# A change to a kernel

A Trainium2 kernel in raw Bass. Each change is traced through the code before it is run; then its result is given, and at the end why.

## The inputs

From the reference program:

~~~python
kernel_name = 'mk_flamingo_gated_d1_seqx_r2_0164e8'
~~~

The reference program's inputs, by name, type and shape:

~~~text
x: float32 [4, 2048, 512]
ctx_768: float32 [4, 77, 384]
g_xattn: float32 [1]
g_ffn: float32 [1]
L0_xattn_Wq: float32 [512, 1024]
L0_xattn_Wk: float32 [384, 1024]
L0_xattn_Wv: float32 [384, 1024]
L0_xattn_Wo: float32 [1024, 512]
L0_xattn_bo: float32 [512]
L0_ffn_W: float32 [8, 512, 512]
L0_ffn_b: float32 [8, 512]
L0_ffn_logits: float32 [8]
L0_ffn_u: float32 [8]
~~~

## The kernel

This version passes the check below. Parts that the changes do not touch are left out, as marked.

~~~python
from contextlib import ExitStack
import concourse.bass as bass
from concourse import mybir
ALU = mybir.AluOpType
ACT = mybir.ActivationFunctionType
AX = mybir.AxisListType
F32 = mybir.dt.float32
F16 = mybir.dt.float16
U32 = mybir.dt.uint32
P = 128
HEADS = 16
DH = 64
# ... lines 13 to 15 left out
PROB_BITS = 14
WF_BITS = 13
FLOOR = 1e-15
def flamingo_layer(nc, x, ctx_in, g_xattn, g_ffn, wq, wk, wv, wo, bo, ffn_w, ffn_b, logits, u, out):
    B, SQ, D = x.shape
    _, J, CD = ctx_in.shape
    ID = HEADS * DH
    HJ = HEADS * J
    NOPS = ffn_w.shape[0]
    KT = D // P
    CT = CD // P
    HP = ID // P
    BJ = B * J
    NQ = SQ // P
    NC = -(-HJ // P)
    PW = 2 * J
    BODY = (NC - 1) * P
    TAIL = HJ - BODY
    TH = TAIL // 2
    LOW = NC * P
    KEYS = 2 * NC * P
# ... lines 37 to 39 left out
    BANKS = [(h, min(h + HB, HEADS)) for h in range(0, HEADS, HB)]
# ... lines 41 to 44 left out
    with ExitStack() as stack:
        def sb(name, shape, dt=F32):
            return stack.enter_context(nc.sbuf_tensor(name, shape, dt))
        def sem(name):
            return stack.enter_context(nc.semaphore(name))
        class Carve:
            def __init__(self, base):
                self.base, self.at = base, 0
            def take(self, words):
                self.at += words
                return self.base[:, self.at - words:self.at]
        A_WORDS = B * HJ
        SLOT_WORDS = B * KEYS // 2
        assert HP * D <= A_WORDS
        fold_area = sb("fold_area", [P, (KT - 1) * SLOT_WORDS + A_WORDS])
        def folded(k):
            return fold_area[:, k * SLOT_WORDS:k * SLOT_WORDS + A_WORDS].bitcast(F16).rearrange("p (s b n) -> p s b n", s=2, b=B)
        a_split = [folded(k) for k in range(KT)]
# ... lines 63 to 75 stand in the diff
        slots = [slot(t) for t in range(KT)]
        vw_area = sb("vw_area", [P, KT * SLOT_WORDS])
        vw = vw_area[:, :].bitcast(F16).rearrange("p (t b c n) -> p t b c n", t=KT, b=B, n=P)
        c = Carve(vw_area)
        wv_raw = c.take(CT * ID).rearrange("p (k n) -> p k n", k=CT)
        ctx_raw = c.take(B * CD)[0:J, :].rearrange("p (b n) -> p b n", b=B)
        assert c.at <= SLOT_WORDS
        c.at = SLOT_WORDS
        wf_raw = c.take(KT * D).rearrange("p (k n) -> p k n", k=KT)
        c.at = 2 * SLOT_WORDS
        wk_raw = c.take(CT * ID).rearrange("p (k n) -> p k n", k=CT)
        ctxT = c.take(CT * BJ).rearrange("p (k n) -> p k n", k=CT)
        v_stage = [c.take(2 * BJ).rearrange("p (e n) -> p e n", e=2)]
        assert c.at <= 3 * SLOT_WORDS
        c.at = 3 * SLOT_WORDS
        wq_raw = c.take(KT * ID).rearrange("p (k n) -> p k n", k=KT)
        v_stage.append(c.take(2 * BJ).rearrange("p (e n) -> p e n", e=2))
        assert c.at <= 4 * SLOT_WORDS
        early = sb("early", [P, 8 * D])
        c = Carve(early)
        xs = c.take(D).bitcast(F16).rearrange("p (s n) -> p s n", s=2)
# ... lines 97 to 107 stand in the diff
        kT = c.take(HP * BJ).rearrange("p (h n) -> p h n", h=HP)
        wqT = c.take(HP * D).rearrange("p (h n) -> p h n", h=HP)
        c = Carve(late)
        x2s = c.take(D).bitcast(F16).rearrange("p (s n) -> p s n", s=2)
        probs = c.take(HJ)
        ps = c.take(KEYS // 2).bitcast(F16)
        pT = c.take(KEYS // 2).bitcast(F16).rearrange("p (c n) -> p c n", n=P)
# ... lines 115 to 123 left out
        VV, WO, KK, WQ, WF = range(5)
        FROM = [0, 6, 9, 14, 17]
        PARTS = [5, 2, 4, 2, 1]
        amax, top, pow2, rcp = red[:, 20:25], red[:, 25:30], red[:, 30:35], red[:, 35:40]
        scale_v, scale_q, scale_f, back_o = red[:, 40:41], red[:, 41:42], red[:, 42:43], red[:, 43:44]
# ... lines 129 to 136 left out
        bn1, mv1, rstd1, ve1 = stats[:, 0:6], stats[:, 6:8], stats[:, 8:9], stats[:, 9:10]
        bn2, mv2, rstd2, ve2 = stats[:, 12:18], stats[:, 18:20], stats[:, 20:21], stats[:, 21:22]
        mx, sums = stats[:, 24:40], stats[:, 40:56]
# ... lines 140 to 148 stand in the diff
        v_done, v_copied, v_scaled, v_scaled_end = sem("v_done"), sem("v_copied"), sem("v_scaled"), sem("v_scaled_end")
        k_done, k_copied = sem("k_done"), sem("k_copied")
# ... lines 151 to 157 stand in the diff
        v_staged, v_stage_hi, v_stage_lo = sem("v_staged"), sem("v_stage_hi"), sem("v_stage_lo")
        k_staged, k_stage_hi, k_stage_lo = sem("k_staged"), sem("k_stage_hi"), sem("k_stage_lo")
        vw_turned = [sem(f"vw_turned{t}") for t in range(KT)]
        pick_step, idx_ready, gate_ready = sem("pick_step"), sem("idx_ready"), sem("gate_ready")
        exp_scale_ready, o_scale_ready, f_scale_ready, bias_ready = (
            sem("exp_scale_ready"), sem("o_scale_ready"), sem("f_scale_ready"), sem("bias_ready"))
        x_loaded = [sem(f"x_loaded{r}") for r in range(B)]
        turn_due = sem("turn_due")
        out_stored = [sem(f"out_stored{r}") for r in range(2)]
        x_stats, x_var, ve1_ready, x_rstd, xn_ready, res_ready = (
            sem("x_stats"), sem("x_var"), sem("ve1_ready"), sem("x_rstd"), sem("xn_ready"), sem("res_ready"))
        x_hi, x_lo, xT_turned = sem("x_hi"), sem("x_lo"), sem("xT_turned")
        s_done, mx_ready, shifted, exp_done = sem("s_done"), sem("mx_ready"), sem("shifted"), sem("exp_done")
        sum_ready, rsum_ready, p_ready, p_hi, p_lo, pT_turned, pad_zeroed = (
            sem("sum_ready"), sem("rsum_ready"), sem("p_ready"), sem("p_hi"), sem("p_lo"), sem("pT_turned"), sem("pad_zeroed"))
        p_tail, pT_parts = sem("p_tail"), [sem(f"pT_part{i}") for i in range(3)]
        o_done, x2_ready, x2_stats, x2_var, ve2_ready, x2_rstd, x2n_ready, x2b_ready = (
            sem("o_done"), sem("x2_ready"), sem("x2_stats"), sem("x2_var"), sem("ve2_ready"), sem("x2_rstd"), sem("x2n_ready"), sem("x2b_ready"))
        x2_hi, x2_lo, x2T_turned, x2T_high, f_done, out_ready = (
            sem("x2_hi"), sem("x2_lo"), sem("x2T_turned"), sem("x2T_high"), sem("f_done"), sem("out_ready"))
# ... lines 178 to 190 left out
        def is_first(q, b):
            return isinstance(q, int) and (q, b) == (0, 0)
# ... lines 193 to 210 left out
        def steps(eng, step):
            for n in range(FIRST):
                step(*tile(0, 0, n))
            with eng.Fori(FIRST // B, FIRST // B + LOOPS) as q:
                for n in range(B):
                    step(*tile(q, FIRST % B, n))
            for n in range(FIRST + LOOPS * B, NT + 3):
                step(*tile(0, 0, n))
# ... lines 219 to 237 stand in the diff
            return pair_at(value_place(u))
        def key_bank(v):
            return pair_at(key_place(v))
        def query_bank(n):
            return pair_at(query_place(n))
# ... lines 243 to 261 stand in the diff
            return stage.rearrange("p e (b j) -> p e b j", b=B)
        def pair_of_heads(cols):
            return cols.rearrange("p b (e j) -> p e b j", e=2)
        def one_bank(first, e, start, stop):
            return banks[:, first + e, 0:BJ].rearrange("p (b j) -> p b j", b=B)[:, :, start:stop]
        LAST_LOWS = [(0, 0, BODY - (HP - 1) * PW, LOW), (0, BODY - (HP - 1) * PW, J, TAIL),
                     (1, 0, BODY + TH - (HJ - J), TAIL), (1, BODY + TH - (HJ - J), J, LOW + TAIL - TH)]
        def low(lo, value, scale, hi):
# ... lines 270 to 279 stand in the diff
            for n in range(2):
                cols = slice(n * ID // 2, (n + 1) * ID // 2)
                sp.dma_start(wk_raw[:, :, cols], wk.rearrange("(k p) n -> p k n", p=P)[:, :, cols]).then_inc(wk_loaded[n], 16)
            sp.wait_ge(idx_ready, 1)
            op = sp.value_load(pick_idx[0:1, 0:1], min_val=0, max_val=NOPS - 1)
            sp.dma_start(wf_raw, ffn_w[bass.ds(op, 1), :, :].rearrange("o (k p) n -> p (o k) n", p=P)).then_inc(wf_loaded, 16)
# ... lines 286 to 293 stand in the diff
            def turn_x(q1, b1):
                due(x_lo, nth(q1, b1) + 1)
                if positive(q1, b1, 2):
# ... lines 297 to 299 left out
            def load_x(ql, bl):
                sp.wait_ge(res_ready, nth(ql, bl) - 3)
                sp.dma_start(xin[:, bl, :], x[bl, bass.ds(ql * P, P), :]).then_inc(x_loaded[bl], 16)
            def turn_values(t, start=0, stop=B):
                sp.wait_ge(pads_set, KT)
                sp.wait_ge(vwT_tail, t + 1)
                sp.wait_ge(vwT_lo, lows_after((t + 1) * HP - 1))
                sp.wait_ge(v_stage_lo, staged_before((t + 1) * HP))
                if t == 0:
                    sp.wait_ge(v_done, HP)
                    sp.wait_ge(ctxT_done, B)
                if t == 1:
                    sp.wait_ge(parts_ready[WF], 1)
                if t >= 2:
                    sp.wait_ge(v_stage_lo, staged_before(UNITS))
                    sp.wait_ge(k_done, HP)
                if t == 3:
# ... lines 317 to 333 stand in the diff
                q3, b3 = tile(q, b, -3)
                ql, bl = tile(q, b, 3)
                def store():
                    store_at(q3, b3)
                def store_at(q3, b3):
                    sp.wait_ge(out_ready, nth(q3, b3) + 1)
                    sp.dma_start(out[b3, bass.ds(q3 * P, P), :], outb[:, b3 % 2, :]).then_inc(out_stored[b3 % 2], 16)
# ... lines 341 to 363 left out
                if valid(q):
# ... lines 365 to 370 left out
                    for piece in early:
                        for s, half_ready in enumerate((p_hi, p_lo)):
                            due(half_ready, pieces_done(q, b, piece))
                            sp.dma_start_transpose(turned[:, s * NC:s * NC + EARLY, :],
                                                   ps[:, s * LOW:s * LOW + EARLY * P]).then_inc(pT_parts[s], 16)
                    due(p_tail, nth(q, b) + 1)
                    if early:
                        sp.dma_start_transpose(turned[:, EARLY:NC, :], ps[:, EARLY * P:LOW]).then_inc(pT_parts[2], 16)
# ... lines 379 to 384 stand in the diff
            for r in range(2):
                sp.wait_ge(out_stored[r], 16 * (NT // 2))
        @block.gpsimd
        def _(pool):
# ... lines 389 to 392 left out
            pool.dma_start(gate_in[:, 0:1], g_xattn.rearrange("(a n) -> a n", a=1).to_broadcast([P, 1])).then_inc(gates_loaded, 16)
            pool.dma_start(gate_in[:, 1:2], g_ffn.rearrange("(a n) -> a n", a=1).to_broadcast([P, 1])).then_inc(gates_loaded, 16)
# ... lines 395 to 403 left out
            def residual(q1, b1):
                if positive(q1, b1, 4):
                    pool.wait_ge(out_ready, nth(q1, b1) - 3)
                nc.gpsimd.tensor_tensor(res[:, b1, :], xin[:, b1, :], bias[:, 0, :], ALU.add).then_inc(res_ready, 1)
# ... lines 408 to 414 stand in the diff
                nc.gpsimd.tensor_copy(hi, value).then_inc(v_stage_hi, 1)
# ... lines 416 to 424 stand in the diff
                pool.wait_ge(k_staged, n + 1)
                nc.gpsimd.tensor_copy(hi, value).then_inc(k_stage_hi, 1)
                pool.wait_ge(k_stage_hi, n + 1)
                nc.gpsimd.tensor_tensor(lo, value, hi, ALU.subtract).then_inc(k_stage_lo, 1)
            for n in range(staged_before(UNITS)):
                staged_value(n)
# ... lines 431 to 437 stand in the diff
            def weights_low():
                pool.wait_ge(wf_hi, 1)
                for k in range(KT):
                    nc.gpsimd.tensor_tensor(wf_split[:, 1, k, :], wf_again[:, k, :], wf_split[:, 0, k, :], ALU.subtract).then_inc(wf_lo, 1)
                pool.wait_ge(wf_lo, KT)
            def step(q, b):
# ... lines 444 to 462 left out
                if valid(q2):
                    pool.wait_ge(x2_lo if is_last(q2, b2) else x2n_ready, nth(q2, b2) + 1)
                    nc.gpsimd.tensor_tensor(res[:, b2, :], res[:, b2, :], bias[:, 1, :], ALU.add).then_inc(x2b_ready, 1)
# ... lines 466 to 472 stand in the diff
                               banks[:, b, 0:CT * J].rearrange("p (k n) -> p k n", k=CT)).then_inc(ctxT_copied, 1)
            act.wait_ge(small_loaded, 32)
            act.wait_ge(pick_step, 2)
# ... lines 476 to 480 left out
            nc.scalar.activation(pick[0:1, 48:56], pick[0:1, 40:48], ACT.Ln, scale=-1.0).then_inc(pick_step, 1)
            act.wait_ge(gates_loaded, 32)
            nc.scalar.activation(gates, gate_in, ACT.Tanh).then_inc(gate_ready, 1)
            def x_high(q1, b1):
                act.wait_ge(xn_ready, nth(q1, b1) + 1)
                if positive(q1, b1, 1):
                    act.wait_ge(xT_turned, nth(q1, b1, 16))
                nc.scalar.activation(xs[:, 0, :], xn, ACT.Copy, scale=2.0 ** XN_BITS).then_inc(x_hi, 1)
            for h0, h1 in V_GROUPS:
                act.wait_ge(v_done, h1)
                nc.scalar.copy(vT[:, h0:h1, :], banks[:, h0:h1, 0:BJ]).then_inc(v_copied, 1)
            def copy_k(h):
                act.wait_ge(k_done, h + 2)
# ... lines 494 to 500 stand in the diff
            copy_k(0)
            def value_high(t, h):
                u = t * HP + h
                act.wait_ge(vwT_done, 2 * (u + 1))
                if staged(u):
                    n = staged_before(u)
                    if n >= 2:
                        act.wait_ge(v_stage_lo, n - 1)
                    nc.scalar.copy(v_stage[n % 2], banks[:, value_bank(u):value_bank(u) + 2, 0:BJ]).then_inc(v_staged, 1)
                else:
                    nc.scalar.copy(pair_of_heads(slots[t][:, :, h * PW:(h + 1) * PW]), pair_banks(value_bank(u))).then_inc(vwT_hi, 1)
            for t in range(KT):
# ... lines 513 to 546 stand in the diff
            def step(q, b):
                q1, b1 = tile(q, b, 1)
                q2, b2 = tile(q, b, -2)
                if valid(q2):
# ... lines 551 to 553 left out
                    nc.scalar.activation(x2s[:, 0, :], x2n, ACT.Copy, scale=2.0 ** XN_BITS).then_inc(x2_hi, 1)
# ... lines 555 to 559 left out
                if valid(q):
# ... lines 561 to 565 left out
                    act.wait_ge(p_hi, pieces_done(q, b, last))
# ... lines 567 to 580 left out
            def exponentials(q, b, k):
                cols = slice(BANKS[k][0] * J, BANKS[k][1] * J)
                act.wait_ge(shifted, nth(q, b, NB) + k + 1)
                nc.scalar.activation(probs[:, cols], probs[:, cols], ACT.Exp, scale=exp_scale).then_inc(exp_done, 1)
            def probs_high(q, b, piece):
                h0, h1 = heads_of(piece)
# ... lines 587 to 594 left out
                nc.scalar.activation(ps[:, h0 * J:h1 * J], probs[:, h0 * J:h1 * J], ACT.Copy,
                                     scale=2.0 ** PROB_BITS).then_inc(p_hi, 1)
            steps(act, step)
        @block.vector
        def _(dve):
# ... lines 600 to 617 left out
            def power_of_two(m, bank, at=0):
                dve.wait_ge(amax_spread[m], 1)
                nc.vector.reduce_max(top[:, m:m + 1], banks[:, bank, at:at + P], AX.X).then_inc(pow_step[m], 1)
                dve.wait_ge(pow_step[m], 1)
                nc.vector.tensor_scalar(pow2[:, m:m + 1].bitcast(U32), top[:, m:m + 1].bitcast(U32), 0x7F800000, None,
                                        ALU.bitwise_and).then_inc(pow_step[m], 1)
                dve.wait_ge(pow_step[m], 2)
                nc.vector.reciprocal(rcp[:, m:m + 1], pow2[:, m:m + 1]).then_inc(pow_step[m], 1)
# ... lines 626 to 630 left out
            def x_normalized(q1, b1):
                dve.wait_ge(x_rstd, nth(q1, b1) + 1)
                nc.vector.tensor_scalar(xn, xin[:, b1, :], mv1[:, 0:1], rstd1, ALU.subtract, ALU.mult).then_inc(xn_ready, 1)
            def x_low(q1, b1):
                dve.wait_ge(x_hi, nth(q1, b1) + 1)
                low(xs[:, 1, :], xn, 2.0 ** XN_BITS, xs[:, 0, :]).then_inc(x_lo, 1)
# ... lines 637 to 657 left out
            nc.vector.scalar_tensor_tensor(out=scale_v, in0=rcp[:, VV:VV + 1], scalar=2.0 ** FOLD_BITS, in1=rcp[:, WO:WO + 1],
                                           op0=ALU.mult, op1=ALU.mult).then_inc(scale_v_ready, 1)
            dve.wait_ge(scale_v_ready, 1)
            for h0, h1 in ((0, 1), (1, 2), (2, 5)):
                nc.vector.tensor_scalar(vT[:, h0:h1, :], vT[:, h0:h1, :], scale_v, None, ALU.mult).then_inc(v_scaled, 1)
            def value_low(t, h):
# ... lines 664 to 667 left out
                dve.wait_ge(vwT_hi, highs_after(u))
                if h < HP - 1:
                    cols = slice(h * PW, (h + 1) * PW)
                    nc.vector.tensor_tensor(pair_of_heads(slots[t][:, :, LOW + h * PW:LOW + (h + 1) * PW]), pair_banks(first),
                                            pair_of_heads(slots[t][:, :, cols]), ALU.subtract).then_inc(vwT_lo, 1)
                else:
                    for e, start, stop, beyond in LAST_LOWS:
                        key = (HEADS - 2 + e) * J
                        nc.vector.tensor_tensor(slots[t][:, :, key + beyond + start:key + beyond + stop], one_bank(first, e, start, stop),
                                                slots[t][:, :, key + start:key + stop], ALU.subtract).then_inc(vwT_lo, 1)
            for t in range(KT):
# ... lines 679 to 739 stand in the diff
                                           in1=pow2[:, WQ:WQ + 1], op0=ALU.mult, op1=ALU.mult).then_inc(exp_scale_ready, 1)
            nc.vector.scalar_tensor_tensor(out=back_o, in0=pow2[:, VV:VV + 1], scalar=back * 2.0 ** -PROB_BITS,
                                           in1=pow2[:, WO:WO + 1], op0=ALU.mult, op1=ALU.mult).then_inc(o_scale_ready, 1)
            dve.wait_ge(gate_ready, 1)
            nc.vector.scalar_tensor_tensor(out=f_scale, in0=pow2[:, WF:WF + 1], scalar=2.0 ** (-WF_BITS - XN_BITS),
                                           in1=gates[:, 1:2], op0=ALU.mult, op1=ALU.mult).then_inc(f_scale_ready, 1)
            dve.wait_ge(o_scale_ready, 1)
            nc.vector.tensor_tensor(o_scale, back_o, gates[:, 0:1], ALU.mult).then_inc(o_scale_ready, 1)
# ... lines 748 to 750 left out
            def step(q, b):
# ... lines 752 to 755 left out
                def maxima(k):
                    h0, h1 = BANKS[k]
                    dve.wait_ge(s_done, nth(q, b, NB) + k + 1)
                    nc.vector.reduce_max(mx[:, h0:h1], by_head(s_ps[b % 2][:, k, 0:(h1 - h0) * J]), AX.X).then_inc(mx_ready, 1)
                def shift(k):
                    h0, h1 = BANKS[k]
# ... lines 762 to 764 left out
                def softmax(piece):
                    h0, h1 = heads_of(piece)
# ... lines 767 to 775 left out
                def probs_low(piece):
                    h0, h1 = heads_of(piece)
# ... lines 778 to 852 left out
        def _(pe):
            def split_products(ps, lhs, rhs, first, last):
                for n, (l, r) in enumerate(((0, 0), (0, 1), (1, 0))):
                    mm = nc.tensor.matmul(ps, lhs(l), rhs(r), start=first and n == 0, stop=last and n == 2)
                return mm
            def spread(m, bank, at=0):
                pe.wait_ge(amax_ready[m], 1)
                nc.tensor.transpose(banks[:, bank, at:at + P], amax[:, m:m + 1].to_broadcast([P, P]), ident[:, :]).then_inc(amax_spread[m], 1)
            def keep_running(count):
                for _ in range(count):
# ... lines 863 to 878 stand in the diff
                for k in range(CT):
                    mm = nc.tensor.matmul(banks[:, h, 0:BJ], wv_raw[:, k, h * P:(h + 1) * P], ctxT[:, k, :],
                                          start=k == 0, stop=k == CT - 1)
                mm.then_inc(v_done, 1)
            def keys_of(h):
                if h % (HP // 2) == 0:
                    pe.wait_ge(wk_loaded[h // (HP // 2)], 16)
                for k in range(CT):
                    mm = nc.tensor.matmul(banks[:, k_bank(h), 0:BJ], wk_raw[:, k, h * P:(h + 1) * P], ctxT[:, k, :],
                                          start=k == 0, stop=k == CT - 1)
                mm.then_inc(k_done, 1)
            pe.wait_ge(v_copied, 3)
            keys_of(0)
# ... lines 892 to 897 stand in the diff
                for h in (2 * n, 2 * n + 1):
                    for k in range(KT):
                        mm = nc.tensor.transpose(banks[:, query_bank(n) + h % 2, k * P:(k + 1) * P],
                                                 wq_raw[:, k, h * P:(h + 1) * P], ident[:, :])
                    mm.then_inc(wqT_done, 1)
            def value_bank_free(u):
                if staged(u):
                    pe.wait_ge(v_staged, staged_before(u) + 1)
                else:
                    pe.wait_ge(vwT_lo, lows_after(u))
# ... lines 908 to 936 stand in the diff
                    nc.tensor.matmul(banks[:, first + e, 0:BJ], weights[rows, h, t * P:(t + 1) * P], data[rows, h, :],
                                     start=True, stop=True).then_inc(done, 1)
            for t in range(KT):
                for h in range(HP):
                    u = t * HP + h
                    taken_before(value_place(u))
                    if u < 3:
                        pe.wait_ge(v_scaled, u + 1)
                    if u == 0:
                        pe.wait_ge(pow_step[WO], 1)
                    if u == 1:
                        pe.wait_ge(pow_step[VV], 1)
                    if u == 3:
                        pe.wait_ge(k_copied, 1)
# ... lines 951 to 988 stand in the diff
                    if positive(q, b, 2):
                        pe.wait_ge(shifted, nth(q, b, len(BANKS)) + n + 1 - 2 * len(BANKS))
                    elif is_first(q, b):
# ... lines 992 to 1076 left out
~~~

## The check

Each version is built for the chip and then run in the instruction-level simulator with its race detector on. The run must end, and the outputs must be finite and agree with the reference within bounds. A version can fail by a data race, a semaphore race, a deadlock, NaN or inf, wrong values, a read of memory that it has not written, or a refusal by the build. The simulator fills memory that was never written with NaN and refuses most reads of bytes that still belong to an earlier tile. The race detector takes semaphore waits and drains, with what follows from them, as order. Queue order serves between TensorE's matmuls and transposes, except in the row-tile case below; on another engine it does not order a compute instruction's write after an earlier compute instruction's read, whatever the distance. It also counts as data races, when nothing orders them, two engines on one PSUM bank and 32-partition quadrant, reads included; two matmuls from different row tiles of one tiling mode into one bank and quadrant; and two Pool instructions in which different Q7 cores both read or both write the same 16 partitions, the cores being counted from each operand's start partition. A wait on an engine's compute instruction covers its earlier compute instructions. Most reads of SBUF or PSUM bytes last written under another tensor's name are refused, padding included.

## Change 1, to the kernel above

~~~diff
--- before.py
+++ after.py
@@ -63,13 +63,14 @@
         wo_raw = fold_area[:, (KT - 1) * SLOT_WORDS:(KT - 1) * SLOT_WORDS + HP * D].rearrange("p (h n) -> p h n", h=HP)
         last_slot = sb("last_slot", [P, SLOT_WORDS])
         c = Carve(last_slot)
+        bias = c.take(2 * D).rearrange("p (k n) -> p k n", k=2)
         res = c.take(4 * D).rearrange("p (r n) -> p r n", r=4)
         outb = c.take(2 * D).rearrange("p (r n) -> p r n", r=2)
-        bias = c.take(2 * D).rearrange("p (k n) -> p k n", k=2)
         x2T = c.take(D).bitcast(F16).rearrange("p (s k n) -> p s k n", s=2, k=KT)
         x2n = c.take(D)
         assert c.at <= SLOT_WORDS
-        wf_again = last_slot[:, 2 * D:6 * D].rearrange("p (k n) -> p k n", k=KT)
+        assert 2 * D <= KEYS // 2
+        wf_again = last_slot[:, 4 * D:8 * D].rearrange("p (k n) -> p k n", k=KT)
         def slot(t):
             words = last_slot[:, :] if t == KT - 1 else fold_area[:, t * SLOT_WORDS:(t + 1) * SLOT_WORDS]
             return words.bitcast(F16).rearrange("p (b n) -> p b n", b=B)
@@ -97,11 +98,11 @@
         xin = c.take(4 * D).rearrange("p (r n) -> p r n", r=4)
         xT = c.take(2 * D).bitcast(F16).rearrange("p (r s k n) -> p r s k n", r=2, s=2, k=KT)
         xn = c.take(D)
+        c.at = 2 * D
+        vT = c.take(HP * BJ).rearrange("p (h n) -> p h n", h=HP)
+        assert c.at <= 7 * D
         c.at = 3 * D
-        vT = c.take(HP * BJ).rearrange("p (h n) -> p h n", h=HP)
-        assert c.at <= 8 * D
-        c.at = 3 * D
-        k_stage = c.take(2 * BJ).rearrange("p (e n) -> p e n", e=2)
+        k_stage = [c.take(2 * BJ).rearrange("p (e n) -> p e n", e=2), v_stage[1]]
         assert c.at <= 5 * D
         late = sb("late", [P, HP * D + HP * BJ])
         c = Carve(late)
@@ -140,9 +141,11 @@
         banks = stack.enter_context(nc.psum_tensor("banks", [P, 8, 512], F32))
         s_ps = [banks[:, 0:3, :], banks[:, 5:8, :]]
         o_ps, f_ps = banks[:, 3, :], banks[:, 4, :]
-        ctx_loaded, wf_loaded, small_loaded, gates_loaded, bias_loaded, wf_reloaded = (
-            sem("ctx_loaded"), sem("wf_loaded"), sem("small_loaded"), sem("gates_loaded"), sem("bias_loaded"), sem("wf_reloaded"))
-        wv_loaded, wo_loaded, wq_loaded, wk_loaded = ([sem(f"{w}_loaded{n}") for n in range(2)] for w in ("wv", "wo", "wq", "wk"))
+        wf_loaded, small_loaded, gates_loaded, bias_loaded, wf_reloaded = (
+            sem("wf_loaded"), sem("small_loaded"), sem("gates_loaded"), sem("bias_loaded"), sem("wf_reloaded"))
+        wo_loaded, wq_loaded, wk_loaded = ([sem(f"{w}_loaded{n}") for n in range(2)] for w in ("wo", "wq", "wk"))
+        ctx_loaded = [sem(f"ctx_loaded{b}") for b in range(B)]
+        wv_loaded = [sem(f"wv_loaded{n}") for n in range(3)]
         ident_zero, ident_ready, floor_set, consts_set, pads_set = (
             sem("ident_zero"), sem("ident_ready"), sem("floor_set"), sem("consts_set"), sem("pads_set"))
         ctxT_done, ctxT_copied = sem("ctxT_done"), sem("ctxT_copied")
@@ -151,7 +154,7 @@
         parts_ready, amax_ready, amax_spread, pow_step = (
             [sem(f"{w}{m}") for m in range(5)] for w in ("parts_ready", "amax_ready", "amax_spread", "pow_step"))
         scale_v_ready, scale_q_ready, scale_f_ready = sem("scale_v_ready"), sem("scale_q_ready"), sem("scale_f_ready")
-        wqT_done, wqT_copied, k_scaled = sem("wqT_done"), sem("wqT_copied"), [sem(f"k_scaled{n}") for n in range(2)]
+        wqT_done, wqT_copied = sem("wqT_done"), sem("wqT_copied")
         wf_scaled, wf_hi, wf_lo = sem("wf_scaled"), sem("wf_hi"), sem("wf_lo")
         a_done, a_hi, a_lo = sem("a_done"), sem("a_hi"), sem("a_lo")
         vwT_done, vwT_hi, vwT_tail, vwT_lo = sem("vwT_done"), sem("vwT_hi"), sem("vwT_tail"), sem("vwT_lo")
@@ -219,19 +222,24 @@
         UNITS = KT * HP
         ROUND = [0, 4, 6, 2]
         LOWS = 4
-        SPREAD_AT = 512 - P
-        STAGED_EACH = 5
-        VISITS = [7, 12, 17, 22]
+        STAGED_EACH = 4
+        PROJECTED_AFTER = [7, 10, 13]
+        SPREAD_AFTER = 18
+        TURNED_AFTER = 24
+        V_PIECES = [(0, 2), (2, 4), (4, 8)]
         V_GROUPS = [(0, 2), (2, 4), (4, 6), (6, 7), (7, 8)]
         K_ORDER = [KT - 1, *range(KT - 1)]
+        OTHERS = len(PROJECTED_AFTER) + 1 + HP // 2
         def value_place(u):
-            return u + 2 * sum(u > w for w in VISITS)
+            return u + sum(u > w for w in PROJECTED_AFTER) + 3 * (u > SPREAD_AFTER) + 2 * (u > TURNED_AFTER)
+        def project_place(n):
+            return value_place(PROJECTED_AFTER[n]) + 1
+        def spread_place():
+            return value_place(SPREAD_AFTER) + 1
         def query_place(n):
-            return value_place(VISITS[n]) + 1
-        def project_place(n):
-            return query_place(n) + 1
+            return spread_place() + 1 + n if n < 2 else value_place(TURNED_AFTER) + n - 1
         def key_place(v):
-            return UNITS + 2 * len(VISITS) + v
+            return UNITS + OTHERS + v
         def pair_at(place):
             return ROUND[place % len(ROUND)]
         def value_bank(u):
@@ -243,19 +251,13 @@
         def k_bank(h):
             return 2 + h if h < 2 else pair_at(project_place(h // 2 - 1)) + h % 2
         def staged(u):
-            return u % STAGED_EACH == 4
+            return u % STAGED_EACH == 1
         def staged_before(u):
-            return u // STAGED_EACH
+            return (u + 2) // STAGED_EACH
         def highs_after(u):
             return u + 1 - staged_before(u + 1)
         def lows_after(u):
             return highs_after(u) + (u + 1) // HP * (LOWS - 1)
-        def key_staged(v):
-            return v % STAGED_EACH == 3
-        def key_staged_before(v):
-            return (v + 1) // STAGED_EACH
-        def key_highs_after(v):
-            return v + 1 - key_staged_before(v + 1)
         def pair_banks(first):
             return banks[:, first:first + 2, 0:BJ].rearrange("p e (b j) -> p e b j", b=B)
         def pair_of_stage(stage):
@@ -270,10 +272,13 @@
             return nc.vector.scalar_tensor_tensor(out=lo, in0=value, scalar=scale, in1=hi, op0=ALU.mult, op1=ALU.subtract)
         @block.sync
         def _(sp):
-            sp.dma_start(ctx_raw, ctx_in.rearrange("b j d -> j b d")).then_inc(ctx_loaded, 16)
+            for b in range(B):
+                sp.dma_start(ctx_raw[:, b, :], ctx_in[b, :, :]).then_inc(ctx_loaded[b], 16)
+            for n, (h0, h1) in enumerate(V_PIECES):
+                cols = slice(h0 * P, h1 * P)
+                sp.dma_start(wv_raw[:, :, cols], wv.rearrange("(k p) n -> p k n", p=P)[:, :, cols]).then_inc(wv_loaded[n], 16)
             sp.dma_start(pick[0:1, 0:NOPS], logits.rearrange("(a n) -> a n", a=1)).then_inc(small_loaded, 16)
             sp.dma_start(pick[0:1, 8:8 + NOPS], u.rearrange("(a n) -> a n", a=1)).then_inc(small_loaded, 16)
-            sp.dma_start(wv_raw[:, :, ID // 2:ID], wv.rearrange("(k p) n -> p k n", p=P)[:, :, ID // 2:ID]).then_inc(wv_loaded[1], 16)
             for n in range(2):
                 rows = slice(n * HP // 2, (n + 1) * HP // 2)
                 sp.dma_start(wo_raw[:, rows, :], wo.rearrange("(h p) n -> p h n", p=P)[:, rows, :]).then_inc(wo_loaded[n], 16)
@@ -286,8 +291,7 @@
             for n in range(2):
                 rows = slice(n * KT // 2, (n + 1) * KT // 2)
                 sp.dma_start(wq_raw[:, rows, :], wq.rearrange("(k p) n -> p k n", p=P)[:, rows, :]).then_inc(wq_loaded[n], 16)
-            for r in range(2):
-                sp.dma_start(xin[:, r, :], x[r, 0:P, :]).then_inc(x_loaded[r], 16)
+            sp.dma_start(xin[:, 0, :], x[0, 0:P, :]).then_inc(x_loaded[0], 16)
             def due(semaphore, count):
                 sp.wait_ge(semaphore, count)
                 sp.sem_inc(turn_due, 1)
@@ -317,17 +321,22 @@
                     sp.wait_ge(wqT_done, HP)
                     sp.wait_ge(parts_ready[WQ], 2)
                 for b in range(start, stop):
+                    if t == KT - 1 and b == B - 1:
+                        sp.wait_ge(k_stage_lo, staged_before(UNITS))
                     sp.dma_start_transpose(vw[:, t, b, :, :], slots[t][:, b, :]).then_inc(vw_turned[t], 16)
             for t in range(KT - 1):
                 turn_values(t)
+            sp.wait_ge(vwT_done, 2 * UNITS)
             turn_x(0, 0)
             turn_values(KT - 1, 0, B // 2)
             turn_x(0, 1)
-            turn_values(KT - 1, B // 2, B)
-            sp.wait_ge(vw_turned[KT - 1], 16 * B)
+            sp.wait_ge(vw_turned[KT - 1], 16 * B // 2)
             sp.dma_start(bias[:, 0, :], bo.rearrange("(a n) -> a n", a=1).to_broadcast([P, D])).then_inc(bias_loaded, 16)
             sp.dma_start(bias[:, 1, :], ffn_b[bass.ds(op, 1), :].to_broadcast([P, D])).then_inc(bias_loaded, 16)
-            sp.dma_start(wf_again, ffn_w[bass.ds(op, 1), :, :].rearrange("o (k p) n -> p (o k) n", p=P)).then_inc(wf_reloaded, 16)
+            turn_values(KT - 1, B // 2, B)
+            def load_wf():
+                sp.wait_ge(vw_turned[KT - 1], 16 * B)
+                sp.dma_start(wf_again, ffn_w[bass.ds(op, 1), :, :].rearrange("o (k p) n -> p (o k) n", p=P)).then_inc(wf_reloaded, 16)
             def step(q, b):
                 q1, b1 = tile(q, b, 1)
                 q2, b2 = tile(q, b, -2)
@@ -379,6 +388,8 @@
                     due(p_lo, pieces_done(q, b, last))
                     start = NC + EARLY if early else 0
                     sp.dma_start_transpose(turned[:, start:, :], ps[:, start * P:]).then_inc(pT_turned, 16)
+                if is_first(q, b):
+                    load_wf()
                 if is_last(q, b):
                     store()
             steps(sp, step)
@@ -408,7 +419,7 @@
             for t in range(KT):
                 nc.gpsimd.memset(slots[t].rearrange("p b (s n) -> p (b s) n", s=2)[:, :, BODY + TAIL + TH:LOW], 0.0).then_inc(pads_set, 1)
             def staged_value(n):
-                t, h = divmod(n * STAGED_EACH + 4, HP)
+                t, h = divmod(n * STAGED_EACH + 1, HP)
                 value = pair_of_stage(v_stage[n % 2])
                 hi, lo = (pair_of_heads(slots[t][:, :, at + h * PW:at + (h + 1) * PW]) for at in (0, LOW))
                 pool.wait_ge(v_staged, n + 1)
@@ -416,9 +427,9 @@
                 pool.wait_ge(v_stage_hi, n + 1)
                 nc.gpsimd.tensor_tensor(lo, value, hi, ALU.subtract).then_inc(v_stage_lo, 1)
             def staged_key(n):
-                turn, h = divmod(n * STAGED_EACH + 3, HP)
+                turn, h = divmod(n * STAGED_EACH + 1, HP)
                 k = K_ORDER[turn]
-                value = pair_of_stage(k_stage)
+                value = pair_of_stage(k_stage[n % 2])
                 hi, lo = (pair_of_heads(a_split[k][:, s, :, h * PW:(h + 1) * PW]) for s in range(2))
                 if k < KT - 1:
                     pool.wait_ge(vw_turned[k], 16 * B)
@@ -431,7 +442,7 @@
                 if n == 4:
                     x_scale(0, 0)
             x_scale(0, 1)
-            for n in range(key_staged_before(UNITS)):
+            for n in range(staged_before(UNITS)):
                 staged_key(n)
             pool.wait_ge(a_done, 2 * UNITS)
             nc.gpsimd.memset(ps.rearrange("p (s n) -> p s n", s=2)[:, :, BODY + TAIL + TH:LOW], 0.0).then_inc(pad_zeroed, 1)
@@ -466,7 +477,6 @@
             steps(pool, step)
         @block.scalar
         def _(act):
-            act.dma_start(wv_raw[:, :, 0:ID // 2], wv.rearrange("(k p) n -> p k n", p=P)[:, :, 0:ID // 2]).then_inc(wv_loaded[0], 16)
             for b in range(B):
                 act.wait_ge(ctxT_done, b + 1)
                 nc.scalar.copy(ctxT[:, :, b * J:(b + 1) * J],
@@ -494,7 +504,9 @@
                 nc.scalar.copy(kT[:, h:h + 2, :], banks[:, k_bank(h):k_bank(h) + 2, 0:BJ]).then_inc(k_copied, 1)
             def copy_q(n):
                 act.wait_ge(wqT_done, 2 * n + 2)
-                nc.scalar.copy(wqT[:, 2 * n:2 * n + 2, :], banks[:, query_bank(n):query_bank(n) + 2, :]).then_inc(wqT_copied, 1)
+                act.wait_ge(scale_q_ready, 1)
+                nc.scalar.activation(wqT[:, 2 * n:2 * n + 2, :], banks[:, query_bank(n):query_bank(n) + 2, :], ACT.Copy,
+                                     scale=scale_q).then_inc(wqT_copied, 1)
             act.wait_ge(scale_v_ready, 1)
             act.wait_ge(v_copied, len(V_GROUPS))
             nc.scalar.activation(vT[:, 5:HP, :], vT[:, 5:HP, :], ACT.Copy, scale=scale_v).then_inc(v_scaled_end, 1)
@@ -513,34 +525,36 @@
                 for h in range(HP):
                     value_high(t, h)
                     u = t * HP + h
-                    if u in VISITS:
-                        n = VISITS.index(u)
-                        copy_q(n)
-                        if n < len(VISITS) - 1:
-                            copy_k(2 * n + 2)
-                    if u == VISITS[3] + 3:
-                        act.wait_ge(scale_q_ready, 1)
-                        nc.scalar.activation(kT[:, 0:HP // 2, :], kT[:, 0:HP // 2, :], ACT.Copy, scale=scale_q).then_inc(k_scaled[0], 1)
-                act.wait_ge(vwT_hi, highs_after((t + 1) * HP - 1))
-                nc.scalar.copy(slots[t][:, :, LOW + BODY:LOW + BODY + TAIL], slots[t][:, :, BODY:HJ]).then_inc(vwT_tail, 1)
+                    if h == HP - 1:
+                        act.wait_ge(vwT_hi, highs_after(u))
+                        nc.scalar.copy(slots[t][:, :, LOW + BODY:LOW + BODY + TAIL], slots[t][:, :, BODY:HJ]).then_inc(vwT_tail, 1)
+                    if u in PROJECTED_AFTER:
+                        copy_k(2 * PROJECTED_AFTER.index(u) + 2)
+                    if u in (SPREAD_AFTER + 1, SPREAD_AFTER + 2):
+                        copy_q(u - SPREAD_AFTER - 1)
+                    if u == TURNED_AFTER:
+                        x_high(0, 0)
+                        copy_q(2)
+                        copy_q(3)
+            act.dma_start(xin[:, 1, :], x[1, 0:P, :]).then_inc(x_loaded[1], 16)
             for turn, k in enumerate(K_ORDER):
                 if k < KT - 1:
                     act.wait_ge(vw_turned[k], 16 * B)
                 for h in range(HP):
                     v = turn * HP + h
                     act.wait_ge(a_done, 2 * (v + 1))
-                    if key_staged(v):
-                        n = key_staged_before(v)
-                        if n:
-                            act.wait_ge(k_stage_lo, n)
-                        nc.scalar.copy(k_stage, banks[:, key_bank(v):key_bank(v) + 2, 0:BJ]).then_inc(k_staged, 1)
+                    if staged(v):
+                        n = staged_before(v)
+                        if n == 0:
+                            act.wait_ge(v_stage_lo, staged_before(UNITS))
+                        if n >= 2:
+                            act.wait_ge(k_stage_lo, n - 1)
+                        nc.scalar.copy(k_stage[n % 2], banks[:, key_bank(v):key_bank(v) + 2, 0:BJ]).then_inc(k_staged, 1)
                     else:
                         nc.scalar.copy(pair_of_heads(a_split[k][:, 0, :, h * PW:(h + 1) * PW]), pair_banks(key_bank(v))).then_inc(a_hi, 1)
-                    if v == 1:
-                        x_high(0, 0)
-                    if v == 20:
+                    if v == 22:
                         x_high(0, 1)
-            act.wait_ge(k_stage_lo, key_staged_before(UNITS))
+            act.wait_ge(k_stage_lo, staged_before(UNITS))
             for r in range(2, B):
                 act.dma_start(xin[:, r, :], x[r, 0:P, :]).then_inc(x_loaded[r], 16)
             act.wait_ge(exp_scale_ready, 1)
@@ -679,61 +693,56 @@
                 for h in range(HP):
                     value_low(t, h)
                     u = t * HP + h
-                    if u == VISITS[0]:
+                    if u == PROJECTED_AFTER[0]:
                         dve.wait_ge(wf_loaded, 16)
                         part(WF, 0, wf_raw)
                         largest(WF)
                         key_part(0)
-                    if u in VISITS[1:3]:
-                        n = VISITS.index(u)
+                    if u in PROJECTED_AFTER[1:]:
+                        n = PROJECTED_AFTER.index(u)
                         dve.wait_ge(wq_loaded[n - 1], 16)
                         part(WQ, n - 1, wq_raw[:, (n - 1) * KT // 2:n * KT // 2, :])
                         key_part(n)
-                    if u == VISITS[1] + 1:
-                        dve.wait_ge(k_copied, 3)
-                        power_of_two(WF, k_bank(4), SPREAD_AT)
-                        dve.wait_ge(pow_step[WF], 3)
-                        nc.vector.tensor_scalar(scale_f, rcp[:, WF:WF + 1], 2.0 ** WF_BITS, None, ALU.mult).then_inc(scale_f_ready, 1)
-                    if u == VISITS[2]:
+                    if u == PROJECTED_AFTER[2] + 1:
                         largest(WQ)
-                    if u == VISITS[2] + 2:
                         key_part(3)
                         largest(KK)
-                    if u == VISITS[3]:
+                    if u == PROJECTED_AFTER[2] + 3:
                         x_moments(0, 0)
                         dve.wait_ge(x_stats, 1)
                         x_variance()
-                    if u == VISITS[3] + 1:
-                        power_of_two(KK, pair_at(project_place(3)))
-                        power_of_two(WQ, pair_at(project_place(3)) + 1)
+                    if u == SPREAD_AFTER:
+                        power_of_two(KK, pair_at(spread_place()))
+                        power_of_two(WQ, pair_at(spread_place()) + 1)
                         dve.wait_ge(pow_step[KK], 3)
                         dve.wait_ge(pow_step[WQ], 3)
                         nc.vector.scalar_tensor_tensor(out=scale_q, in0=rcp[:, KK:KK + 1], scalar=2.0 ** FOLD_BITS, in1=rcp[:, WQ:WQ + 1],
                                                        op0=ALU.mult, op1=ALU.mult).then_inc(scale_q_ready, 1)
-                        dve.wait_ge(scale_q_ready, 1)
-                    if u == VISITS[3] + 4:
-                        nc.vector.tensor_scalar(kT[:, HP // 2:HP, :], kT[:, HP // 2:HP, :], scale_q, None, ALU.mult).then_inc(k_scaled[1], 1)
+                        power_of_two(WF, pair_at(spread_place()), P)
+                    if u == TURNED_AFTER - 1:
+                        x_normalized(0, 0)
+                    if u == TURNED_AFTER + 1:
+                        x_low(0, 0)
+            dve.wait_ge(pow_step[WF], 3)
+            nc.vector.tensor_scalar(scale_f, rcp[:, WF:WF + 1], 2.0 ** WF_BITS, None, ALU.mult).then_inc(scale_f_ready, 1)
             for turn, k in enumerate(K_ORDER):
                 if k < KT - 1:
                     dve.wait_ge(vw_turned[k], 16 * B)
                 for h in range(HP):
                     v = turn * HP + h
                     cols = slice(h * PW, (h + 1) * PW)
-                    if not key_staged(v):
-                        dve.wait_ge(a_hi, key_highs_after(v))
+                    if not staged(v):
+                        dve.wait_ge(a_hi, highs_after(v))
                         nc.vector.tensor_tensor(pair_of_heads(a_split[k][:, 1, :, cols]), pair_banks(key_bank(v)),
                                                 pair_of_heads(a_split[k][:, 0, :, cols]), ALU.subtract).then_inc(a_lo, 1)
-                    if v == 0:
-                        x_normalized(0, 0)
-                    if v == 2:
-                        x_low(0, 0)
+                    if v == 5:
                         x_moments(0, 1)
-                    if v == 3:
+                    if v == 6:
                         dve.wait_ge(x_stats, 2)
                         x_variance()
-                    if v == 6:
+                    if v == 10:
                         x_normalized(0, 1)
-                    if v == 22:
+                    if v == 24:
                         x_low(0, 1)
             back = 2.0 ** -FOLD_BITS
             nc.vector.scalar_tensor_tensor(out=exp_scale, in0=pow2[:, KK:KK + 1], scalar=back * 2.0 ** -XN_BITS * DH ** -0.5,
@@ -863,16 +872,17 @@
                     nc.tensor.transpose(banks[:, HP - 1, 0:P], ident[:, :], ident[:, :])
             pe.wait_ge(ident_ready, 1)
             keep_running(14)
-            pe.wait_ge(ctx_loaded, 16)
             for b in range(B):
+                pe.wait_ge(ctx_loaded[b], 16)
                 for k in range(CT):
                     mm = nc.tensor.transpose(banks[:, b, k * J:(k + 1) * J], ctx_raw[:, b, k * P:(k + 1) * P], ident[0:J, 0:J])
                 mm.then_inc(ctxT_done, 1)
-            keep_running(8)
+            keep_running(4)
             pe.wait_ge(ctxT_copied, B)
             for h in range(HP):
-                if h % (HP // 2) == 0:
-                    pe.wait_ge(wv_loaded[h // (HP // 2)], 16)
+                for n, (h0, h1) in enumerate(V_PIECES):
+                    if h == h0:
+                        pe.wait_ge(wv_loaded[n], 16)
                 if h == HP - 1:
                     pe.wait_ge(v_copied, 1)
                     spread(WO, 0)
@@ -892,6 +902,7 @@
             spread(VV, 4)
             keys_of(1)
             def query_turned(n):
+                taken_before(query_place(n))
                 if n == 0:
                     for half in range(2):
                         pe.wait_ge(wq_loaded[half], 16)
@@ -908,29 +919,27 @@
             def query_bank_free(n):
                 pe.wait_ge(wqT_copied, n + 1)
             def project_bank_free(n):
-                if n < len(VISITS) - 1:
-                    pe.wait_ge(k_copied, n + 2)
-                    if n == 1:
-                        pe.wait_ge(pow_step[WF], 1)
+                pe.wait_ge(k_copied, n + 2)
+            def spread_bank_free():
+                for m in (KK, WQ, WF):
+                    pe.wait_ge(pow_step[m], 1)
+            def key_bank_free(v):
+                if staged(v):
+                    pe.wait_ge(k_staged, staged_before(v) + 1)
                 else:
-                    pe.wait_ge(pow_step[KK], 1)
-                    pe.wait_ge(pow_step[WQ], 1)
-            def key_bank_free(v):
-                if key_staged(v):
-                    pe.wait_ge(k_staged, key_staged_before(v) + 1)
-                else:
-                    pe.wait_ge(a_lo, key_highs_after(v))
+                    pe.wait_ge(a_lo, highs_after(v))
             def taken_before(place):
                 last = place - len(ROUND)
-                for n in range(len(VISITS)):
-                    if last == query_place(n):
-                        return query_bank_free(n)
-                    if last == project_place(n):
-                        return project_bank_free(n)
+                if last in map(query_place, range(HP // 2)):
+                    return query_bank_free([query_place(n) for n in range(HP // 2)].index(last))
+                if last in map(project_place, range(len(PROJECTED_AFTER))):
+                    return project_bank_free([project_place(n) for n in range(len(PROJECTED_AFTER))].index(last))
+                if last == spread_place():
+                    return spread_bank_free()
                 if last >= key_place(0):
                     key_bank_free(last - key_place(0))
                 elif last >= 0:
-                    value_bank_free(last - 2 * sum(last > project_place(n) for n in range(len(VISITS))))
+                    value_bank_free([value_place(u) for u in range(UNITS)].index(last))
             def unit(first, weights, data, t, h, done):
                 for e in range(2):
                     rows = slice(DH * e, DH * e + DH)
@@ -951,38 +960,38 @@
                     if u == 5:
                         pe.wait_ge(v_scaled_end, 1)
                     unit(value_bank(u), wo_raw, vT, t, h, vwT_done)
-                    if u in VISITS:
-                        n = VISITS.index(u)
-                        taken_before(query_place(n))
-                        query_turned(n)
+                    if u in PROJECTED_AFTER:
+                        n = PROJECTED_AFTER.index(u)
                         taken_before(project_place(n))
-                        if n < len(VISITS) - 1:
-                            if n == 1:
-                                spread(WF, k_bank(2 * n + 2), SPREAD_AT)
-                            keys_of(2 * n + 2)
-                            keys_of(2 * n + 3)
-                        else:
-                            spread(KK, pair_at(project_place(n)))
-                            spread(WQ, pair_at(project_place(n)) + 1)
+                        keys_of(2 * n + 2)
+                        keys_of(2 * n + 3)
+                    if u == SPREAD_AFTER:
+                        taken_before(spread_place())
+                        spread(WF, pair_at(spread_place()), P)
+                        spread(KK, pair_at(spread_place()))
+                        spread(WQ, pair_at(spread_place()) + 1)
+                        query_turned(0)
+                        query_turned(1)
+                    if u == TURNED_AFTER:
+                        query_turned(2)
+                        query_turned(3)
             pe.wait_ge(k_copied, HP // 2)
             pe.wait_ge(wqT_copied, HP // 2)
             for turn, k in enumerate(K_ORDER):
                 for h in range(HP):
                     v = turn * HP + h
-                    if v in (0, HP // 2):
-                        pe.wait_ge(k_scaled[v // (HP // 2)], 1)
                     taken_before(key_place(v))
                     unit(key_bank(v), wqT, kT, k, h, a_done)
             LAST_TURN = UNITS - HP
             def keys_folded(n):
                 taken = max(v for v in range(UNITS) if key_bank(v) == n // 2 * 2)
                 needed = LAST_TURN + -(-BANKS[n][1] // 2) - 1
-                pe.wait_ge(a_lo, key_highs_after(max(taken, needed)))
-                pe.wait_ge(k_stage_lo, key_staged_before(needed + 1))
-                pe.wait_ge(k_staged, key_staged_before(max(taken, needed) + 1))
+                pe.wait_ge(a_lo, highs_after(max(taken, needed)))
+                pe.wait_ge(k_stage_lo, staged_before(needed + 1))
+                pe.wait_ge(k_staged, staged_before(max(taken, needed) + 1))
             def all_folded():
-                pe.wait_ge(a_lo, key_highs_after(UNITS - 1))
-                pe.wait_ge(k_stage_lo, key_staged_before(UNITS))
+                pe.wait_ge(a_lo, highs_after(UNITS - 1))
+                pe.wait_ge(k_stage_lo, staged_before(UNITS))
             def scores(q, b):
                 pe.wait_ge(xT_turned, nth(q, b, 16) + 16)
                 for n, (h0, h1) in enumerate(BANKS):
~~~

### Trace

1. Hunks, in order.
- `last_slot`: `bias` moves first; `res`, `outb` shift; `wf_again` becomes words 4D to 8D.
- `early`: `vT` starts at 2D; `k_stage` becomes two buffers, the second being `v_stage[1]`.
- Semaphores: `ctx_loaded` per b, `wv_loaded` three, `k_scaled` gone.
- Places: three projections after u=7, 10, 13, one spread place after 18, queries after 18 and 24; staging at u%4==1 for values and keys.
- SP: ctx and `wv` in pieces, only `xin[0]` early, split last turn, bias after half, `load_wf` in the first step.
- Pool: new staged indices.
- ACT: `copy_q` scales by `scale_q`; `x_high(0, 0)` at u=24; `xin[1]` load.
- DVE: parts, spreads and x work moved; `kT` scaling gone.
- PE: matching waits.

2. Sizes. HP = 8; the printed constants imply KT = 4, D = 512, B = 4. J is 77, the second dimension of `ctx_768`; it fits three score banks and is used for sums. HJ = 1232, NC = 10, KEYS = 2560, SLOT_WORDS = 5120, BJ = 308.
`last_slot`: bias 0–1024, res 1024–3072, outb 3072–4096, x2T to 4608, x2n to 5120. It fits exactly.
`vT`: 1024 + 2464 = 3488, under 7D = 3584.

3. Can bias overwrite a slot 3 half that is still unturned? Each b holds 1280 words. Bias lies in b=0. SP waits `vw_turned[KT - 1]` at 16 * 4 // 2 = 32, with only b=0 and b=1 issued by then, so 32 means both are complete. `res[0]` and `res[1]` are words 1024–2048, inside b=0 and b=1, so a residual following `bias_loaded` is also safe. `load_wf` waits for 64 before writing 2048–4096.

4. `wf_again` now covers `res[2]`, `res[3]` and both `outb`; the old ranges (words 1024–3072) covered the same four rows. The order of `weights_low` against residual 2 is in left-out lines of the Pool step. The new danger is lateness: `load_wf()` runs after `due(p_lo, ...)` of step 0. If DVE waits on `wf_reloaded` before that p_lo, there is a cycle. `weights_low` is a function called from a step, and ACT's visible code before its step has no wait on the reload; the wait on `wf_reloaded` is in left-out lines, so this stays open.

5. Places by hand. u=0–7 at 0–7, project0 8, u=8–10 at 9–11, project1 12, u=11–13 at 13–15, project2 16, u=14–18 at 17–21, spread 22, queries 23 and 24, u=19–24 at 25–30, queries 31 and 32, u=25–31 at 33–39, keys from 32 + 8 = 40. No gap or duplicate.
`taken_before(12)` has last 8, project0, giving `k_copied` 2. Place 20 has last 16, giving `k_copied` 4. Place 26 has last 22, giving `pow_step` of KK, WQ and WF. Place 27 gives `wqT_copied` 1, place 28 gives 2, 35 gives 3, 36 gives 4. Every predecessor is covered.

6. Staging counts: `(u + 2) // 4` is 0 at u=1, 1 at u=2, 1 at u=5, 8 at 32. `highs_after(7)` = 8 - 2 = 6, lows 9. u=7, 15, 23 and 31 are not staged, so the four last lows remain. Pool's `n * 4 + 1` gives 1, 5, ..., 29, agreeing with ACT. `n - 1` waits free the two-buffer rotation correctly: n=2 waits for low 1.

7. Spread banks: place 22 is pair 6. WF goes to bank 6 at column 128, KK to bank 6 at 0, WQ to bank 7. Does PE write bank 6 while DVE reads it? DVE first waits `amax_spread[KK]`, which comes after the WF transpose in PE's queue. WQ is another bank, and the following queries are in pairs 2 and 0. PE returns at place 26 only after all three maxima. No collision.

8. Deadlock around u=18. PE needs `amax_ready` of KK and WQ, which DVE gives after `value_low(14)`; `key_part(3)` concerns the pair copied by ACT after u=13. DVE after low 18 gives `scale_q_ready`; ACT runs `copy_q(0)` after u=19 and `copy_q(1)` after u=20; PE needs them at u=21 and 22. PE's `spread_bank_free` at u=20 depends only on DVE work begun after low 18. The chain advances.

9. Around u=24: DVE normalizes x after low 23, requiring Pool's `x_scale(0, 0)` after staged n=4 (u=17). That needs the variance issued by DVE at u=16. ACT then does `x_high(0, 0)`, `copy_q(2)`, `copy_q(3)`. PE's query places 31 and 32 need units 21 and 22, already read by then. DVE does `x_low` at u=25, outside the staged test. No cycle. `xn` is 7D–8D and `xs` 0–D, both clear of `vT`.

10. Shared early bytes: `xin[1]` is 1024–1536, under `vT`. ACT loads it after `value_high(3, 7)`, which waited `vwT_done` 64, so all reads of `vT` are finished. `xT` 2560–3584 also overlaps `vT`; the new `sp.wait_ge(vwT_done, 2 * UNITS)` closes it. `k_stage[0]` at 1536–2152 is written after `a_done`, later in PE's queue than every value unit, and `xin[2:4]` wait for `k_stage_lo` 8.

11. `k_stage[1]` is at offset 4096–4712 of vw slot 3, which is inside b=3 (3840–5120). The last transpose waits `k_stage_lo` 8 before it overwrites. The first staged key copy waits `v_stage_lo` 8. Does any key need that last transpose? K_ORDER is 3, 0, 1, 2, and only k < 3 waits on `vw_turned`; no cycle. The earlier b=0 to 2 do not touch the buffer.

12. DVE's own writes after reads: `x_variance()` at v=6 replaces `mv1`, read by the first normalization. Between them `x_low(0, 0)` waits on `x_hi`, which follows `xn_ready`; ordered. `x_normalized(0, 1)` rewrites `xn` after `x_rstd` 2, and Pool gives that after `x_var` 2, later than `x_low` on DVE. Pool's `x_scale(0, 1)` needs DVE at v=6; ACT waits for Pool's work behind it only from v=9 on, so both progress.
SP's `turn_x(0, 1)` needs DVE v=24, ACT v=22, DVE v=10 and the first turn, all earlier.

13. Arithmetic: `scale_q` moves from `kT` to `wqT`, so the product is the same and `exp_scale` needs no change. ACT waits `scale_q_ready` before the [P, 1] scale; PSUM to SBUF fp32 is legal. PE still waits for four `k_copied` and four `wqT_copied`. `scale_f` follows `pow_step[WF]` 3.

14. `keys_folded(0)`: taken 28, needed 26, so `a_lo` 22, `k_stage_lo` 7, `k_staged` 7. Staged keys up to 25 are seven. For n=1, needed 29 gives 8. Correct.

15. Weighing: no printed access is left unordered. The riskiest new access is `k_stage[1]` inside `vw`, closed by `sp.wait_ge(k_stage_lo, staged_before(UNITS))` before b=3. The residual doubt is the unseen consumer of the late `wf_again` load, where a deadlock would be the form of failure. The forecast is a pass.

Verdict before the run: it passes the check (chance of passing: 77 in 100).

### Result

The version passed the check. It also gave the right result on a Trainium2 chip.

## Why change 1 passed

A near version failed with a data race:

~~~text
PsumBankConflict: PSUM bank conflict (core 0): DVE READ(banks) and the earlier PE WRITE(banks) both use PSUM bank 6, partitions 0-31, and nothing orders them: the earlier instruction is PE instruction #121 and engine DVE is only synchronized with PE instructions through #119.
Prior Instruction I-2627 :  PE Matmult wait:S[amax_ready4]>=1 out=[dt.float32@banks_set+3200:[[4096, 128], [1, 128]]] in=[dt.float32@ident_set:[[128, 128], [1, 128]], dt.float32@red_set+24:[[64, 128], [0, 128]]] start_tensor_calc=True stop_tensor_calc=True is_transpose=True tile_size=(128, 128) tile_position=(0, 0)  update:S[amax_spread4]++1
[cut]
~~~

From that version to this one:

~~~diff
--- before.py
+++ after.py
@@ -968,7 +968,7 @@
                     if u == SPREAD_AFTER:
                         taken_before(spread_place())
+                        spread(WF, pair_at(spread_place()), P)
                         spread(KK, pair_at(spread_place()))
                         spread(WQ, pair_at(spread_place()) + 1)
-                        spread(WF, pair_at(spread_place()), P)
                         query_turned(0)
                         query_turned(1)
~~~

The easiest place to break was PSUM bank 6 at the spread place. `spread_place()` is 22 and `ROUND[22 % 4]` is 6. Bank 6 receives the KK transpose at column 0 and the WF transpose at column 128, and DVE reads the KK columns first.

DVE's `power_of_two(KK, pair_at(spread_place()))` waits only on `amax_spread[KK]`. A wait on an engine's compute instruction covers its earlier compute instructions, so this one covers PE's `spread(WF, pair_at(spread_place()), P)` if that stands before `spread(KK, ...)`. It does here. WQ goes to bank 7. PE returns to bank 6 only at place 26, after `spread_bank_free` has waited for `pow_step` of KK, WQ and WF.

The near version put WF last. Its message names the prior write: `amax_ready4` is WF, and offset 3200 is bank 6 (3072) plus 128. That is PE #121, while DVE is synchronized through #119, which matches KK, then WQ, then WF. The DVE read is likely the KK `reduce_max`; the message does not name it.

The deciding rule comes from the message and from the Trainium skill's PSUM page: two engines conflict by bank and quadrant, even at disjoint columns.

The trace in hindsight. The forecast was right. Step 7 decided it: it placed WF "in PE's queue" before the KK increment, which is the order that the near version broke. Step 4's lateness doubt over `load_wf()` rested on left-out lines; the result settles that no deadlock arises. Step 12 relied on the unseen body of `x_scale`. Step 14 rested on the unprinted HB; with six heads a bank its counts 22, 7, 7 and 8 recount correctly.

To carry over. When a change puts several TensorE outputs for another engine's reads into one PSUM bank, check that the first read's wait covers every write to that bank and quadrant that does not itself wait for the read, not just the write of its own columns.
